# A change to a kernel

A Trainium2 kernel in raw Bass. Each change is traced through the code before it is run; then its result is given, and at the end why.

## The inputs

From the reference program:

~~~python
kernel_name = 'mk_cond_seq_d1_seqx_r2_a43de0'
~~~

The reference program's inputs, by name, type and shape:

~~~text
x: float32 [16, 512, 512]
cond_1024: float32 [16, 512]
mask_BxSxSx11_ik0: int32 [16, 512, 512, 11]
L0_cond_W_self: float32 [512, 1024]
L0_cond_b_self: float32 [512]
L0_cond_w_bias: float32 [11]
L0_cond_b_bias: float32 []
L0_cond_Wq: float32 [2, 512, 512]
L0_cond_bq: float32 [2, 512]
L0_cond_Wk: float32 [2, 512, 512]
L0_cond_bk: float32 [2, 512]
L0_cond_Wout: float32 [2, 16, 32, 512]
L0_cond_bout: float32 [2, 512]
~~~

## The kernel

This version passes the check below. Parts that the changes do not touch are left out, as marked.

~~~python
from contextlib import ExitStack
import concourse.bass as bass
import numpy as np
from concourse import mybir
F32 = mybir.dt.float32
F32R = mybir.dt.float32r
I32 = mybir.dt.int32
ALU = mybir.AluOpType
ACT = mybir.ActivationFunctionType
AX_X = mybir.AxisListType.X
P = 128
F = 512
FC = F // P
N = 512
T = N // P
M = 20
L = 11
H = 16
DH = F // H
D = 2
H4 = P // DH
HG = H // H4
GD = HG * D
BLK = H4 * M
S = GD * BLK
SH = S // 2
QG = HG * H4
MA = 16
MR = M - MA
WC = HG + 1
XL = 2
FL = 1
G2 = HG // 2
GU = FC * G2
LG = 3
VD = H4 + HG
NEG = -9000000000000000.0
SCALE = 1.0 / np.sqrt(DH)
def build(nc, B, a, out):
    KV = B * M
    VB_ROWS = (P // M) * M
    v_chunks = [(r, min(VB_ROWS, KV - r)) for r in range(0, KV, VB_ROWS)]
    with ExitStack() as ctx:
        def sb(name, shape, dt=F32, stack=ctx):
            return stack.enter_context(nc.sbuf_tensor(name, shape, dt))
        def sem(name):
            return ctx.enter_context(nc.semaphore(name))
        gen = ctx.enter_context(nc.psum_tensor("gen", [P, 2, 512], F32))
        aff = ctx.enter_context(nc.psum_tensor("aff", [P, 2, 2, 512], F32))
        tp = ctx.enter_context(nc.psum_tensor("tp", [P, 2, 512], F32))
        w1h, w1l = sb("w1h", [P, FC, F], F32R), sb("w1l", [P, FC, F], F32R)
        wq = sb("wq", [P, HG, D, F])
        ident = sb("ident", [P, P])
        wb = sb("wb", [P, L + 1])
        qb = sb("qb", [P, FC, B])
        bself = sb("bself", [P, FC])
        nz = sb("nz", [P, N])
# ... lines 58 to 73 stand in the diff
        ssum = sb("ssum", [P, T, D * QG])
        rcp = sb("rcp", [P, T, D * QG])
        xh, xl = sb("xh", [P, FC, N], F32R), sb("xl", [P, FC, N], F32R)
        def slots(*held):
            made = {}
            for k in range(max(len(h) for h in held)):
                with ExitStack() as own:
                    for n, h in enumerate(held):
                        name, shape, dt = h[min(k, len(h) - 1)]
                        made.setdefault(name, sb(name if k < len(h) else f"{name}_held{k}", shape, dt, own))
            return made
        weights, feats = [P, FC, D, F], [P, FC, KV]
        pro = slots(
            [("wself", [P, 2, FC, F], F32)],
            [("kvx", feats, F32), ("kvl", feats, F32R)],
            [("bqd", [P, GD, D * QG], F32)],
# ... lines 90 to 93 left out
            [("kvnz", [P, B, M], F32)],
            [("c4", [D * QG, B, M], F32)],
            [("qT", [P, FC, B], F32)],
# ... lines 97 to 101 left out
            [("bo", [P, D, HG], F32)])
        wkT, wkh, wkl, woT, woh, wol = (pro[n] for n in ("wkT", "wkh", "wkl", "woT", "woh", "wol"))
        kvx, kvh, kvl, kvnz, sfkvh, sfkvl = (pro[n] for n in ("kvx", "kvh", "kvl", "kvnz", "sfkvh", "sfkvl"))
        bqd, ones_r, c4, qT, bkc, bo = (pro[n] for n in ("bqd", "ones_r", "c4", "qT", "bkc", "bo"))
# ... lines 106 to 117 stand in the diff
        va = sb("va", [P, HG, 2, H4, DH], F32R)
        vr = sb("vr", [P, 2, H4, DH], F32R)
        kh_dram = nc.dram_tensor("kh_scratch", (P, B * GD * M), F32, kind="Internal").ap()
        c_dram = nc.dram_tensor("c_scratch", (B, S), F32, kind="Internal").ap()
        va_dram = nc.dram_tensor("va_scratch", (B, H4 * D, MA, HG * 2 * DH), F32, kind="Internal").ap()
        vr_dram = nc.dram_tensor("vr_scratch", (B, MR * H4 * D, HG, 2 * DH), F32, kind="Internal").ap()
        nz_dram = nc.dram_tensor("nz_scratch", (B, N), F32, kind="Internal").ap()
        s_small, s_q_in, s_w1, s_w2, s_kvx = sem("small_in"), sem("q_in"), sem("w1_in"), sem("w2_in"), sem("kvx_in")
        s_wk, s_wo, s_wq, s_id = sem("wk_in"), sem("wo_in"), sem("wq_in"), sem("ident_in")
        s_zero, s_w1h, s_w1l, s_kvh, s_kvl = sem("zeroed"), sem("w1_high"), sem("w1_low"), sem("kvx_high"), sem("kvx_low")
        s_wkh, s_wkl, s_woh, s_wol = sem("wk_high"), sem("wk_low"), sem("wo_high"), sem("wo_low")
        s_onesr, s_q, s_qb = sem("ones_set"), sem("q_ready"), sem("qb_done")
        s_kvs, s_kvnz, s_kvq = sem("kv_sums"), sem("kv_nonzero"), sem("kv_query")
        s_sfk, s_sfkf, s_sfkh, s_sfkl = sem("kv_feat"), sem("kv_feat_full"), sem("kv_feat_high"), sem("kv_feat_low")
        s_kp, s_k, s_cp, s_c4 = sem("k_ready"), sem("k_done"), sem("bqk_ready"), sem("bqk_done")
# ... lines 133 to 144 stand in the diff
        s_g, s_gh, s_gl = sem("g_ready"), sem("g_high_done"), sem("g_low_done")
        s_aff, s_z, s_mx = sem("scores_ready"), sem("z_done"), sem("max_done")
# ... lines 147 to 154 stand in the diff
        SMALL = 9
        U0 = HG
        KEYS = ((1, 3), (1, 3), (1, 3), (0, 1))
        def g_part(g, u):
# ... lines 159 to 164 left out
        def chunk(b, c):
            return b * WC + c
        def batches(eng, body):
            if B > 2:
                with eng.Fori(0, B // 2 - 1) as i:
                    for par in range(2):
                        body(i * 2 + par, par, i, 2)
            body(B - 2, 0, B // 2 - 1, 1)
# ... lines 173 to 180 stand in the diff
                sp.wait_ge(s_nzc, b + 1)
                sp.dma_start(nz_dram[bass.ds(b, 1)].rearrange("o (p t) -> p (o t)", p=P), nzc[:]).then_inc(s_nzst, 16)
            def load_nonzero(b):
                sp.wait_ge(s_nzst, b * 16 + 16)
                sp.dma_start(nz[:], nz_dram[bass.ds(b, 1)].to_broadcast([P, N])).then_inc(s_nzin, 16)
            def load_mask(b):
                sp.dma_start(msk[:].rearrange("p t d m l -> p t (d m l)"),
                             a["mask"][bass.ds(b, 1)].rearrange("o t p e -> p (o t) e")).then_inc(s_mskin, 16)
            def load_k(pair):
                sp.dma_start(khc[:].rearrange("p b g m -> p (b g m)"),
                             kh_dram[:, bass.ds(pair * (2 * GD * M), 2 * GD * M)]).then_inc(s_khin, 16)
            def load_c(b):
                sp.dma_start(cb[:], c_dram[bass.ds(b, 1)].to_broadcast([P, S])).then_inc(s_cin, 16)
            def load_v(b):
                own = va_dram[bass.ds(b, 1)].rearrange("o (h d) m (k e) -> h (o d m) k e", h=H4, e=DH)
                for h in range(H4):
                    r = h * D * MA
                    sp.dma_start(va[r:r + D * MA, :, :, h].rearrange("p g t e -> p (g t) e").bitcast(F32), own[h]).then_inc(s_vin, 16)
                for j in range(HG):
                    r = j * H4 * D * MR
                    sp.dma_start(vrc[r:r + H4 * D * MR].rearrange("p t e -> p (t e)"),
                                 vr_dram[bass.ds(b, 1), :, j].rearrange("o q e -> (o q) e")).then_inc(s_vin, 16)
# ... lines 203 to 207 left out
            for dst, src in ((bself, "bself"), (bkc, "bkc"), (bqc, "bqc"), (bqd, "heads"), (wb, "wb"), (bo, "bo"),
                             (pmask, "pmask")):
                sp.dma_start(dst[:], a[src]).then_inc(s_small, 16)
            sp.dma_start(ident[:], a["ident"]).then_inc(s_small, 16)
            sp.dma_start(wkT[:], a["wkT"]).then_inc(s_wk, 16)
# ... lines 213 to 220 stand in the diff
            sp.wait_ge(s_bqp, GD)
            load_nonzero(0)
            sp.wait_ge(s_k, GD)
            half = B * GD * M // 2
            for s in range(2):
                sp.dma_start(kh_dram[:, s * half:(s + 1) * half],
                             kh.rearrange("p b g m -> p (b g m)")[:, s * half:(s + 1) * half]).then_inc(s_out[s], 16)
            for s in range(2):
                sp.wait_ge(s_out[s], 16)
            load_k(0)
            sp.wait_ge(s_c4, 1)
            sp.dma_start(c_dram.rearrange("b (g m) -> g b m", g=D * QG), c4[:]).then_inc(s_cst, 16)
# ... lines 233 to 236 left out
            for c, (r, nr) in enumerate(v_chunks):
                sp.wait_ge(s_vlo, D * (c + 1))
                for i in range(nr // M):
                    sp.dma_start(va_dram[r // M + i].rearrange("q m e -> m q e"),
                                 vsb[i * M:i * M + MA].rearrange("p h d g t e -> p (h d) (g t e)")).then_inc(s_vst, 16)
                    sp.dma_start(vr_dram[r // M + i].rearrange("(m q) g e -> m q (g e)", m=MR),
# ... lines 243 to 251 stand in the diff
            sp.wait_ge(s_sfq, FC)
            load_nonzero(1)
            def batch(b, slot, i, ahead):
                if ahead == 2 and slot == 0:
                    sp.wait_ge(s_bd, i + 1)
                    load_k(i + 1)
                if ahead == 2:
                    sp.wait_ge(s_rsum, b * 2 + 4)
                    load_rows(b + 2, 0)
                if ahead >= 1:
# ... lines 262 to 284 stand in the diff
            def query():
                pe.wait_ge(s_q_in, 16)
                pe.wait_ge(s_w2, 16)
                for f in range(FC):
                    for c in range(FC):
                        mm = nc.tensor.matmul(gen[:, 0, f * B:(f + 1) * B], w2T[:, c, f * P:(f + 1) * P], qT[:, c, :],
                                              start=(c == 0), stop=(c == FC - 1))
                mm.then_inc(s_q, 1)
            def key_self_feat():
                pe.wait_ge(s_onesr, 1)
                for c in range(FC):
                    pe.wait_ge(s_kvl, c + 1)
                    nc.tensor.matmul(gen[:, 1, 0:KV], ones_r[:], kvh[:, c, :], start=(c == 0), stop=False)
                    mm = nc.tensor.matmul(gen[:, 1, 0:KV], ones_r[:], kvl[:, c, :], start=False, stop=(c == FC - 1))
                mm.then_inc(s_kvs, 1)
                for f in range(FC):
                    cols = slice(f * P, (f + 1) * P)
                    for c in range(FC):
                        if f == 0:
                            pe.wait_ge(s_w1l, c + 1)
                        mm = parts(aff[:, f // 2, f % 2, 0:KV], (w1h[:, c, cols], w1l[:, c, cols]), (kvh[:, c, :], kvl[:, c, :]),
                                   c == 0, c == FC - 1)
                    mm.then_inc(s_sfk, 1)
            def keys():
                for g in range(GD):
# ... lines 310 to 312 left out
                    for c in range(FC):
# ... lines 314 to 316 left out
                        mm = parts(gen[:, g % 2, 0:KV], (wkh[:, c, g % D, cols], wkl[:, c, g % D, cols]),
                                   (sfkvh[:, c, :], sfkvl[:, c, :]), c == 0, c == FC - 1)
                    mm.then_inc(s_kp, 1)
            def bias_products():
                pe.wait_ge(s_k, GD)
                pe.wait_ge(s_bqd, 1)
                for g in range(GD):
                    mm = nc.tensor.matmul(aff[0:D * QG, 0, 0, 0:KV].rearrange("h (b m) -> h b m", m=M), bqd[:, g, :], kh[:, :, g, :],
                                          start=(g == 0), stop=(g == GD - 1))
                mm.then_inc(s_cp, 1)
            def values(c, d):
# ... lines 328 to 331 left out
                for f in range(FC):
                    if n == 0:
                        pe.wait_ge(s_wol, f + 1)
                    mm = parts(tp[0:nr, d, :], (sfkvh[:, f, r:r + nr], sfkvl[:, f, r:r + nr]), (woh[:, f, d, :], wol[:, f, d, :]),
                               f == 0, f == FC - 1)
                mm.then_inc(s_vp, 1)
# ... lines 338 to 341 left out
                return nc.tensor.matmul(acc, ll, rh, start=False, stop=last)
            def self_feat(n, f, between=None):
                if f >= 2:
                    pe.wait_ge(s_sfq, n * FC + (f - 1))
# ... lines 346 to 355 stand in the diff
                    if between is not None and c in KEYS[f]:
                        key_products(between, 2 * f + KEYS[f].index(c))
            def key_products(pair, u, first=False):
                f, k = u // G2, u % G2
                if u == 0:
                    pe.wait_ge(s_bd, pair + 1)
                if u < 2 and not first:
                    pe.wait_ge(s_z, pair * (2 * T) - 1 + u)
                if u >= 2:
                    pe.wait_ge(s_gl, pair * GU + (u - 1))
                for hg in (2 * k, 2 * k + 1):
                    for d in range(D):
                        mm = nc.tensor.matmul(aff[:, k, hg % 2, 0:SH].rearrange("p (b h d m) -> p b h d m", b=2, h=H4, d=D)[:, :, :, d],
                                              wq[:, hg, d, f * P:(f + 1) * P], bd[:, hg * D + d], start=True, stop=True)
                mm.then_inc(s_g, 1)
            def scores(b, slot, pair):
                pe.wait_ge(s_sfl, b * FL + FL)
                pe.wait_ge(s_sfl2, b * (FC - FL) + (FC - FL))
                pe.wait_ge(s_gl, pair * GU + GU)
                for t in range(T):
                    if t < 2:
                        pe.wait_ge(s_u, b * HG + (2 * t + 2))
                    else:
                        pe.wait_ge(s_z, b * T + (t - 1))
                    for f in range(FC):
                        sh, sl = sfh[:, f, t * P:(t + 1) * P], sfl[:, f, t * P:(t + 1) * P]
                        for i, (s, g) in enumerate(((sh, gh), (sh, gl), (sl, gh))):
                            for half in range(2):
                                mm = nc.tensor.matmul(aff[:, t % 2, half, 0:SH], s, g[:, f, slot, half * SH:(half + 1) * SH],
                                                      start=(f == 0 and i == 0), stop=(f == FC - 1 and i == 2))
                    mm.then_inc(s_aff, 1)
            def transposes(b, slot, c):
                if c >= 2:
                    pe.wait_ge(s_wtl, chunk(b, c - 1))
# ... lines 390 to 396 stand in the diff
                pe.wait_ge(s_vr, b + 1)
                pe.wait_ge(s_wtl, chunk(b, 1))
                pe.wait_ge(s_z, b * T + T)
                if slot == 1 and pair is not None:
                    pe.wait_ge(s_gl, pair * GU + GU)
                for k, (t, w) in enumerate(((0, wth), (0, wtl), (1, wth))):
                    for j in range(HG):
                        r = slice(j * H4 * D * MR, (j + 1) * H4 * D * MR)
                        nc.tensor.matmul(pv_bank(j), vr[r, t].rearrange("p h e -> p (h e)"), w[r, 0, :], start=(k == 0), stop=False)
            def attend(b, j):
                pe.wait_ge(s_wtl, chunk(b, j + 2))
                mm = parts(pv_bank(j), tuple(va[:, j, t].rearrange("p h e -> p (h e)") for t in range(2)), (wth[:, j + 1, :], wtl[:, j + 1, :]), False, True)
                mm.then_inc(s_pv, 1)
# ... lines 410 to 431 left out
            def batch(b, slot, i, ahead):
                n = b + 1
                pair = i + 1 if ahead >= 1 and slot == 1 else None
                scores(b, slot, i)
                if ahead >= 1:
# ... lines 437 to 440 left out
                if ahead >= 1:
# ... lines 442 to 445 left out
                attend(b, 0)
                transposes(b, slot, 4)
                for j in range(1, HG):
                    attend(b, j)
# ... lines 450 to 458 stand in the diff
                last.then_inc(s_prod, 1)
            def sf_high(n, slot, f):
                act.wait_ge(s_sfq, n * FC + (f + 1))
                nc.scalar.activation(sfh[:, f, :], sff[slot][:, f, :], ACT.Copy).then_inc(s_sfh, 1)
            def k_blocks(pair):
                act.wait_ge(s_khin, pair * 16 + 16)
                for h in range(H4):
                    r = slice(h * DH, (h + 1) * DH)
                    last = nc.scalar.activation(bd[r, :, :, h, :], khc[r].rearrange("p b g m -> p g b m"), ACT.Copy)
                last.then_inc(s_bd, 1)
            def evict_g(pair, u):
                act.wait_ge(s_g, pair * GU + (u + 1))
                nc.scalar.activation(g_part(gh, u), g_bank(u), ACT.Copy).then_inc(s_gh, 1)
            def evict_wt(b, slot, c):
                act.wait_ge(s_tp, chunk(b, c + 1))
                nc.scalar.activation(wth[:, c, :], tp[:, chunk(slot, c) % 2, :], ACT.Copy).then_inc(s_wth, 1)
            def relu(b, slot, j):
                act.wait_ge(s_u, U0 + b * HG + (j + 1))
                nc.scalar.activation(sff[slot][:, j, :], sff[slot][:, j, :], ACT.Relu, bias=bosum[:, j:j + 1]).then_inc(s_relu, 1)
            def value_high(c, d):
# ... lines 479 to 482 left out
                if c > 0 and d == 0:
                    act.wait_ge(s_vst, 32 * (r // M))
                for g in range(HG):
                    hi = nc.scalar.activation(vsb[0:nr, :, d, g, 0, :].bitcast(F32R),
                                              tp[0:nr, d, g * P:(g + 1) * P].rearrange("p (h e) -> p h e", h=H4), ACT.Copy)
                hi.then_inc(s_vhi, 1)
            act.wait_ge(s_w1, 16)
            for c in range(FC):
                nc.scalar.activation(w1h[:, c], w1raw[:, c], ACT.Copy).then_inc(s_w1h, 1)
            act.wait_ge(s_kvx, 16)
            for c in range(FC):
                nc.scalar.activation(kvh[:, c], kvx[:, c], ACT.Copy).then_inc(s_kvh, 1)
            act.wait_ge(s_small, 16 * SMALL)
            act.wait_ge(s_wk, 16)
            for c in range(FC):
                nc.scalar.activation(wkh[:, c], wkT[:, c], ACT.Copy).then_inc(s_wkh, 1)
                act.wait_ge(s_sfkf, c + 1)
                nc.scalar.activation(sfkvh[:, c, :], sfkv[:, c].rearrange("p b m -> p (b m)"), ACT.Identity,
                                     bias=bself[:, c:c + 1]).then_inc(s_sfkh, 1)
            act.wait_ge(s_wo, 16)
# ... lines 503 to 510 stand in the diff
            value_high(0, 1)
            act.wait_ge(s_zero, 1)
            k_blocks(0)
            act.wait_ge(s_mskin, 16)
            act.wait_ge(s_bqp, GD)
            for g in range(LG):
                labels(0, range(g, L, LG))
# ... lines 518 to 532 left out
                evict_g(0, u)
            def batch(b, slot, i, ahead):
                n, other = b + 1, 1 - slot
                next_g = ahead >= 1 and slot == 1
# ... lines 537 to 556 stand in the diff
                    if ahead >= 1:
                        sf_high(n, other, f)
                    if next_g:
                        evict_g(i + 1, 2 * f + 1)
                evict_wt(b, slot, 0)
                evict_wt(b, slot, 1)
                if next_g:
                    evict_g(i + 1, GU - 2)
                    evict_g(i + 1, GU - 1)
                if ahead >= 1:
                    sf_high(n, other, FC - 1)
                for c in range(2, WC):
# ... lines 569 to 573 left out
        def _(dve):
            def row_sums(n, half, src, s_in, count):
                dve.wait_ge(s_in, count)
                nc.vector.tensor_reduce(rsum[:, 2 * half:2 * half + 2], src, AX_X, ALU.add).then_inc(s_rsum, 1)
# ... lines 578 to 581 left out
                nc.vector.tensor_scalar(nzc[:], rsum[:], 0.0, None, ALU.not_equal).then_inc(s_nzc, 1)
            def add_query(n, slot, f):
                if f == 0:
                    dve.wait_ge(s_nzin, n * 16 + 16)
# ... lines 586 to 594 stand in the diff
                                        ALU.subtract).then_inc(s_sfl, 1)
            def g_low(pair, u):
                dve.wait_ge(s_gh, pair * GU + (u + 1))
                nc.vector.tensor_tensor(g_part(gl, u), g_bank(u), g_part(gh, u).bitcast(F32), ALU.subtract).then_inc(s_gl, 1)
            def wt_low(b, slot, c):
                dve.wait_ge(s_wth, chunk(b, c + 1))
                nc.vector.tensor_tensor(wtl[:, c, :], tp[:, chunk(slot, c) % 2, :], wth[:, c, :].bitcast(F32),
                                        ALU.subtract).then_inc(s_wtl, 1)
            def add_sf(b, slot, j):
                dve.wait_ge(s_pv, b * HG + (j + 1))
                nc.vector.tensor_tensor(sff[slot][:, j, :], pv_bank(j), sff[slot][:, j, :], ALU.add).then_inc(s_u, 1)
# ... lines 606 to 631 stand in the diff
                r, nr = v_chunks[c]
                dve.wait_ge(s_vhi, c * D + d + 1)
                for g in range(HG):
                    lo = nc.vector.tensor_tensor(vsb[0:nr, :, d, g, 1, :].bitcast(F32R),
                                                 tp[0:nr, d, g * P:(g + 1) * P].rearrange("p (h e) -> p h e", h=H4),
                                                 vsb[0:nr, :, d, g, 0, :], ALU.subtract)
                lo.then_inc(s_vlo, 1)
            def key(g):
                dve.wait_ge(s_kp, g + 1)
                nc.vector.tensor_scalar(kh[:, :, g, :], gen[:, g % 2, 0:KV].rearrange("p (b m) -> p b m", m=M), bkc[:, g:g + 1], float(SCALE),
                                        ALU.add, ALU.mult).then_inc(s_k, 1)
            def query_bias(g):
                if g >= 3:
                    dve.wait_ge(s_bqp, g - 2)
                nc.vector.tensor_tensor_reduce(prod[:].rearrange("p t m l -> p (t m l)")[:, (g % 3) * F:(g % 3 + 1) * F],
                                               wq[:, g // D, g % D, :], nz[:], 1.0, bqc[:, g:g + 1],
                                               ALU.mult, ALU.add, bqp[:, g:g + 1]).then_inc(s_bqp, 1)
            nc.vector.memset(ones_r[:].bitcast(F32), 1.0).then_inc(s_onesr, 1)
            nc.vector.memset(bd[:], 0.0).then_inc(s_zero, 1)
            for c in range(FC):
                dve.wait_ge(s_w1h, c + 1)
                nc.vector.tensor_tensor(w1l[:, c], w1raw[:, c], w1h[:, c].bitcast(F32), ALU.subtract).then_inc(s_w1l, 1)
            for c in range(FC):
                dve.wait_ge(s_kvh, c + 1)
                nc.vector.tensor_tensor(kvl[:, c], kvx[:, c], kvh[:, c].bitcast(F32), ALU.subtract).then_inc(s_kvl, 1)
            dve.wait_ge(s_q, 1)
            dve.wait_ge(s_kvs, 1)
            nc.vector.tensor_copy(qb[:].rearrange("p c b -> p (c b)"), gen[:, 0, 0:FC * B]).then_inc(s_qb, 1)
# ... lines 660 to 662 left out
            for f in range(FC):
                nc.vector.tensor_tensor(sfkv[:, f], kvnz[:], qb[:, f, :].unsqueeze(2).to_broadcast([P, B, M]), ALU.mult).then_inc(s_kvq, 1)
            dve.wait_ge(s_small, 16 * SMALL)
            nc.vector.tensor_tensor(bosum[:], bo[:, 0], bo[:, 1], ALU.add).then_inc(s_bo, 1)
            dve.wait_ge(s_kvq, FC)
            for f in range(FC):
                whole = sfkv[:, f].rearrange("p b m -> p (b m)")
                dve.wait_ge(s_sfk, f + 1)
                nc.vector.tensor_tensor(whole, whole, aff[:, f // 2, f % 2, 0:KV], ALU.add).then_inc(s_sfkf, 1)
                dve.wait_ge(s_wkh, f + 1)
                nc.vector.tensor_tensor(wkl[:, f], wkT[:, f], wkh[:, f].bitcast(F32), ALU.subtract).then_inc(s_wkl, 1)
                dve.wait_ge(s_sfkh, f + 1)
                nc.vector.scalar_tensor_tensor(sfkvl[:, f, :], whole, bself[:, f:f + 1], sfkvh[:, f, :].bitcast(F32),
                                               ALU.add, ALU.subtract).then_inc(s_sfkl, 1)
            dve.wait_ge(s_bo, 1)
            nc.vector.tensor_tensor(bosum[:], bosum[:], bself[:], ALU.add).then_inc(s_bo, 1)
            dve.wait_ge(s_wq, 16)
            for g in range(GD):
# ... lines 681 to 684 left out
                else:
                    c = g - (GD - FC)
                    dve.wait_ge(s_woh, c + 1)
                    nc.vector.tensor_tensor(wol[:, c], woT[:, c], woh[:, c].bitcast(F32), ALU.subtract).then_inc(s_wol, 1)
                if g == FC - 1:
                    dve.wait_ge(s_bqp, GD)
                    nc.vector.tensor_tensor(bqd[:], bqd[:], bqp[:].unsqueeze(2).to_broadcast([P, GD, D * QG]), ALU.mult).then_inc(s_bqd, 1)
# ... lines 692 to 699 stand in the diff
            for h in range(2):
                dve.wait_ge(s_out[h], 16)
            add_query(0, 0, 0)
            add_query(0, 0, 1)
            label_mask(0)
            value_low(1, 0)
            g_low(0, 0)
            value_low(1, 1)
            g_low(0, 1)
            label_sum(0, 0)
            add_query(0, 0, 2)
            g_low(0, 2)
            label_sum(0, 1)
            label_bias(0)
            value_low(2, 0)
            g_low(0, 3)
            value_low(2, 1)
            g_low(0, 4)
            add_query(0, 0, 3)
            g_low(0, 5)
            sf_low(0, 0)
            row_sums(1, 1, xn[:], s_xnin, 32)
            nonzero(1, True)
            g_low(0, 6)
            g_low(0, 7)
            dve.wait_ge(s_bo, 2)
            nc.vector.memset(rcp[:, 0, 0:1], 0.0).then_inc(s_u, U0)
            def batch(b, slot, i, ahead):
                n, other = b + 1, 1 - slot
# ... lines 729 to 756 stand in the diff
                if next_g:
# ... lines 758 to 779 stand in the diff
                if ahead >= 1:
                    sf_low(n, other)
                wt_low(b, slot, 3)
                add_sf(b, slot, 0)
                wt_low(b, slot, 4)
                for j in range(1, HG):
                    add_sf(b, slot, j)
# ... lines 787 to 866 stand in the diff
    import concourse.bacc as bacc
    from concourse.bass_utils import run_bass_kernel_spmd
    f32 = np.float32
    B = x.shape[0]
# ... lines 871 to 877 left out
    ins["x"] = np.ascontiguousarray(x.reshape(B, N, FC, P).transpose(0, 3, 2, 1))
    ins["xn"] = np.ascontiguousarray(x.reshape(B, P, T, F))
    edges = np.stack([adj[:, :, :M, :], adj[:, :M].transpose(0, 2, 1, 3)], axis=2)
    ins["mask"] = np.ascontiguousarray(edges.reshape(B, T, P, D * M * L))
    ins["w1T"] = chunked(Ws[:, :F].T)
    ins["w2T"] = chunked(Ws[:, F:].T)
# ... lines 884 to 886 left out
    ins["qT"] = chunked(q.T)
    ins["bself"] = np.ascontiguousarray(bs.reshape(FC, P).T)
    ins["bself_row"] = np.ascontiguousarray(bs.reshape(1, F))
    ins["bo"] = np.ascontiguousarray(bo.reshape(D, HG, P).transpose(2, 0, 1))
    ins["kvx"] = np.ascontiguousarray(x[:, :M].reshape(B * M, FC, P).transpose(2, 1, 0))
    ins["bkc"] = np.ascontiguousarray(bk.reshape(D, HG, P).transpose(2, 1, 0).reshape(P, GD))
    ins["bqc"] = np.ascontiguousarray(bq.reshape(D, HG, P).transpose(2, 1, 0).reshape(P, GD))
    heads = np.zeros((H4, DH, HG, D, HG, H4, D), f32)
    for hg, d, h in np.ndindex(HG, D, H4):
        heads[h, :, hg, d, hg, h, d] = 1
    ins["heads"] = heads.reshape(P, GD, GD * H4)
    ins["wb"] = np.ascontiguousarray(np.broadcast_to(np.concatenate([wbias, bbias.reshape(1)]), (P, L + 1)))
    ins["ident"] = np.eye(P, dtype=f32)
    ins["pmask"] = np.tile(np.repeat(np.eye(H4, dtype=f32), D, axis=0), (HG * MR, 1))
# ... lines 901 to 904 left out
    out = nc.dram_tensor("out_y", (B, P, FC, N), F32, kind="ExternalOutput").ap()
    build(nc, B, aps, out)
    res = run_bass_kernel_spmd(nc, [{f"in_{n}": v for n, v in ins.items()}], core_ids=[0])
    y = res.results[0]["out_y"]
    return np.ascontiguousarray(y.transpose(0, 3, 2, 1).reshape(B, N, F))
~~~

## The check

Each version is built for the chip and then run in the instruction-level simulator with its race detector on. The run must end, and the outputs must be finite and agree with the reference within bounds. A version can fail by a data race, a semaphore race, a deadlock, NaN or inf, wrong values, a read of memory that it has not written, or a refusal by the build. The simulator fills memory that was never written with NaN and refuses most reads of bytes that still belong to an earlier tile. The race detector takes semaphore waits and drains, with what follows from them, as order. Queue order serves between TensorE's matmuls and transposes, except in the row-tile case below; on another engine it does not order a compute instruction's write after an earlier compute instruction's read, whatever the distance. It also counts as data races, when nothing orders them, two engines on one PSUM bank and 32-partition quadrant, reads included; two matmuls from different row tiles of one tiling mode into one bank and quadrant; and two Pool instructions in which different Q7 cores both read or both write the same 16 partitions, the cores being counted from each operand's start partition. A wait on an engine's compute instruction covers its earlier compute instructions. Most reads of SBUF or PSUM bytes last written under another tensor's name are refused, padding included.

## Change 1, to the kernel above

~~~diff
--- before.py
+++ after.py
@@ -58,16 +58,14 @@
         vrc, pmask = sb("vrc", [P, 2, DH]), sb("pmask", [P, H4])
         bosum = sb("bosum", [P, HG])
         bqc, bqp = sb("bqc", [P, GD]), sb("bqp", [P, GD])
-        x = [sb(f"x{s}", [P, FC, N]) for s in range(2)]
+        x = sb("x", [P, FC, N])
         xn = sb("xn", [P, 2, F])
         rsum, nzc = sb("rsum", [P, T]), sb("nzc", [P, T])
         bd = sb("bd", [P, GD, 2, H4, M])
         msk = sb("msk", [P, T, D, M, L], I32)
         prod = sb("prod", [P, T, D * M, L])
-        vb = sb("vb", [P, T, D, M])
-        cond = sb("cond", [P, T, D, M])
+        bx = sb("bx", [P, T, D, M])
         neg = sb("neg", [P, T, D, M])
-        bx = sb("bx", [P, T, D, M])
         cb = sb("cb", [P, S])
         khc = sb("khc", [P, 2, GD, M])
         mx = sb("mx", [P, T, D * QG])
@@ -106,12 +104,14 @@
         sfkv = pro["sfkv"][:].rearrange("p c d f -> p (c d f)")[:, 0:FC * KV].rearrange("p (c b m) -> p c b m", c=FC, b=B)
         w1raw, w2T = pro["wself"][:, 0], pro["wself"][:, 1]
         kh = pro["wself"][:].rearrange("p w c f -> p (w c f)")[:, 0:B * GD * M].rearrange("p (b g m) -> p b g m", b=B, g=GD)
-        xn0 = x[1][:]
-        vsb = x[1][:].rearrange("p c n -> p (c n)").rearrange("p (h d g t e) -> p h d g t e", h=H4, d=D, g=HG, t=2)
+        z1 = sb("z1", [P, T, S])
+        z1_flat = z1[:].rearrange("p t s -> p (t s)")[:, 0:FC * N]
+        xn0 = z1_flat.rearrange("p (t f) -> p t f", t=T)
+        vsb = z1_flat.rearrange("p (h d g t e) -> p h d g t e", h=H4, d=D, g=HG, t=2)
         sfh, sfl = sb("sfh", [P, FC, N], F32R), sb("sfl", [P, FC, N], F32R)
         sff = [sb("sff0", [P, FC, N])]
         gh, gl = sb("gh", [P, FC, 2, S], F32R), sb("gl", [P, FC, 2, S], F32R)
-        z = sb("z", [P, T, S])
+        z = [sb("z0", [P, T, S]), z1]
         zr = sb("zr", [P, T, P])
         sff.append(sb("sff1", [P, FC, N]))
         wth, wtl = sb("wth", [P, WC, N], F32R), sb("wtl", [P, WC, N], F32R)
@@ -133,12 +133,12 @@
         s_bqp, s_bqd = sem("bq_with_bself"), sem("bq_blocks")
         s_vp, s_vhi, s_vlo, s_bo = sem("v_ready"), sem("v_high_done"), sem("v_low_done"), sem("bout_sum")
         s_cst, s_vst = sem("bqk_stored"), sem("v_stored")
-        s_xin = [[sem(f"x{s}_in{c}") for c in range(FC)] for s in range(2)]
+        s_xin = sem("x_in")
         s_out = [sem("out_stored0"), sem("out_stored1")]
         s_mskin, s_khin, s_cin, s_vin = sem("mask_in"), sem("kh_in"), sem("bqk_in"), sem("v_in")
         s_xn0, s_xnin, s_rsum, s_nzc, s_nzst, s_nzin = (sem("rows0_in"), sem("rows_in"), sem("row_sums"), sem("nonzero_rows"), sem("nonzero_stored"),
                                                  sem("nonzero_in"))
-        s_xh, s_xl, s_xl2 = sem("x_high_done"), sem("x_low_done"), sem("x_low_done2")
+        s_xh, s_xl = sem("x_high_done"), sem("x_low_done")
         s_sf, s_sfq, s_sfh, s_sfl, s_sfl2 = (sem("sf_ready"), sem("sf_query_added"), sem("sf_high_done"), sem("sf_low_done"),
                                               sem("sf_low_done2"))
         s_bd = sem("k_blocks_done")
@@ -147,8 +147,8 @@
         s_sub, s_exp, s_sum, s_rcp, s_wr, s_w = (sem("shifted"), sem("exp_done"), sem("sum_done"),
                                            sem("recip_done"), sem("rest_weights_done"), sem("weights_done"))
         s_tp, s_wth, s_wtl = sem("transposed"), sem("wt_high_done"), sem("wt_low_done")
-        s_vz, s_vr, s_pv, s_u, s_relu, s_y = (sem("v_zeroed"), sem("v_rest_done"), sem("attn_ready"), sem("sum_sf_done"),
-                                        sem("relu_done"), sem("out_done"))
+        s_vz, s_vr, s_pv, s_u, s_relu, s_ya, s_y = (sem("v_zeroed"), sem("v_rest_done"), sem("attn_ready"), sem("sum_sf_done"),
+                                        sem("relu_done"), sem("x_added"), sem("out_done"))
         s_prod, s_vred, s_cond, s_neg, s_mk, s_bx = (sem("label_prod"), sem("label_sum"), sem("cond_done"),
                                                      sem("neg_done"), sem("label_bias_done"), sem("bias_done"))
         block = ctx.enter_context(nc.Block())
@@ -173,8 +173,8 @@
             body(B - 1, 1, B // 2 - 1, 0)
         @block.sync
         def _(sp):
-            def load_x(b, slot, c):
-                sp.dma_start(x[slot][:, c, :], a["x"][bass.ds(b, 1), :, c].rearrange("o p n -> p (o n)")).then_inc(s_xin[slot][c], 16)
+            def load_x(b):
+                sp.dma_start(x[:].rearrange("p c n -> p (c n)"), a["x"][bass.ds(b, 1)].rearrange("o p c n -> p (o c n)")).then_inc(s_xin, 16)
             def load_rows(b, half):
                 sp.dma_start(xn[:], a["xn"][bass.ds(b, 1), :, 2 * half:2 * half + 2].rearrange("o p t f -> p (o t) f")).then_inc(s_xnin, 16)
             def store_nonzero(b):
@@ -213,8 +213,7 @@
             sp.dma_start(wq[:], a["wq"]).then_inc(s_wq, 16)
             sp.dma_start(xn0, a["xn"][0]).then_inc(s_xn0, 16)
             sp.dma_start(woT[:], a["woT"]).then_inc(s_wo, 16)
-            for c in range(FC):
-                load_x(0, 0, c)
+            load_x(0)
             load_rows(1, 0)
             load_mask(0)
             store_nonzero(0)
@@ -243,9 +242,9 @@
                                  vsb[i * M + MA:i * M + M].rearrange("p h d g t e -> p (h d) (g t e)")).then_inc(s_vst, 16)
             sp.wait_ge(s_mk, 1)
             load_mask(1)
+            sp.wait_ge(s_xl, FC)
+            load_x(1)
             sp.wait_ge(s_vst, 32 * B)
-            for c in range(FC):
-                load_x(1, 1, c)
             sp.wait_ge(s_vz, 1)
             load_v(0)
             store_nonzero(1)
@@ -262,23 +261,27 @@
                     sp.wait_ge(s_bx, b * T + T)
                     load_c(b + 1)
                 if ahead == 2:
+                    sp.wait_ge(s_xl, b * FC + 2 * FC)
+                    load_x(b + 2)
                     sp.wait_ge(s_rsum, b * 2 + 5)
                     load_rows(b + 2, 1)
-                    store_nonzero(b + 2)
                     sp.wait_ge(s_mk, b + 2)
                     load_mask(b + 2)
+                    store_nonzero(b + 2)
                     sp.wait_ge(s_sfq, b * FC + 2 * FC)
                     load_nonzero(b + 2)
-                for j in range(HG):
-                    sp.wait_ge(s_y, b * HG + (j + 1))
-                    sp.dma_start(out[bass.ds(b, 1), :, j].rearrange("o p n -> p (o n)"), sff[slot][:, j, :]).then_inc(s_out[slot], 16)
-                    if ahead == 2:
-                        load_x(b + 2, slot, j)
                 if ahead >= 1:
                     sp.wait_ge(s_pv, b * HG + HG)
                     load_v(b + 1)
-                if ahead < 2:
-                    sp.wait_ge(s_out[slot], i * (16 * HG) + 16 * HG + 16)
+                    sp.wait_ge(s_ya, b * 16 + 16)
+                    sp.dma_start(out[bass.ds(b, 1)].rearrange("o p c n -> p (o c n)"),
+                                 sff[slot][:].rearrange("p c n -> p (c n)")).then_inc(s_out[slot], 16)
+                else:
+                    for j in range(HG):
+                        sp.wait_ge(s_y, j + 1)
+                        sp.dma_start(out[b, :, j], sff[slot][:, j, :]).then_inc(s_out[slot], 16)
+                    sp.wait_ge(s_out[0], (B // 2) * 16 + 16)
+                    sp.wait_ge(s_out[1], (B // 2 - 1) * 16 + HG * 16 + 16)
             batches(sp, batch)
         @block.tensor
         def _(pe):
@@ -346,10 +349,7 @@
                 cols = slice(f * P, (f + 1) * P)
                 for c in range(FC):
                     if f == 0:
-                        if c < XL:
-                            pe.wait_ge(s_xl, n * XL + (c + 1))
-                        else:
-                            pe.wait_ge(s_xl2, n * (FC - XL) + (c - XL + 1))
+                        pe.wait_ge(s_xl, n * FC + (c + 1))
                     mm = parts(gen[:, f % 2, :], (w1h[:, c, cols], w1l[:, c, cols]), (xh[:, c, :], xl[:, c, :]), c == 0, c == FC - 1)
                     if c == FC - 1:
                         mm.then_inc(s_sf, 1)
@@ -390,7 +390,7 @@
                 for t in range(T):
                     if c == 0:
                         pe.wait_ge(s_w, b * T + (t + 1))
-                    mm = nc.tensor.transpose(tp[:, chunk(slot, c) % 2, t * P:(t + 1) * P], zr[:, t, :] if c == 0 else z[:, t, (c - 1) * P:c * P],
+                    mm = nc.tensor.transpose(tp[:, chunk(slot, c) % 2, t * P:(t + 1) * P], zr[:, t, :] if c == 0 else z[slot][:, t, (c - 1) * P:c * P],
                                              ident[:])
                 mm.then_inc(s_tp, 1)
             def attend_rest(b, slot, pair):
@@ -450,9 +450,10 @@
             batches(pe, batch)
         @block.scalar
         def _(act):
-            def x_high(n, slot, i, c):
-                act.wait_ge(s_xin[slot][c], i * 16 + 16)
-                nc.scalar.activation(xh[:, c, :], x[slot][:, c, :], ACT.Copy).then_inc(s_xh, 1)
+            def x_high(n):
+                act.wait_ge(s_xin, n * 16 + 16)
+                for c in range(FC):
+                    nc.scalar.activation(xh[:, c, :], x[:, c, :], ACT.Copy).then_inc(s_xh, 1)
             def labels(n, some):
                 for l in some:
                     last = nc.scalar.activation(prod[:, :, :, l], msk[:, :, :, :, l].rearrange("p t d m -> p t (d m)"), ACT.Copy, scale=wb[:, l:l + 1])
@@ -503,8 +504,7 @@
             act.wait_ge(s_sfkl, FC)
             for c in range(FC):
                 nc.scalar.activation(woh[:, c], woT[:, c], ACT.Copy).then_inc(s_woh, 1)
-            for c in range(FC):
-                x_high(0, 0, 0, c)
+            x_high(0)
             act.wait_ge(s_cp, 1)
             nc.scalar.activation(c4[:].rearrange("h b m -> h (b m)"), aff[0:D * QG, 0, 0, 0:KV], ACT.Copy).then_inc(s_c4, 1)
             value_high(0, 0)
@@ -537,20 +537,16 @@
                 if next_g:
                     k_blocks(i + 1)
                 if ahead >= 1:
+                    act.wait_ge(s_sf, b * FC + FC)
+                    x_high(n)
                     act.wait_ge(s_mskin, n * 16 + 16)
                     act.wait_ge(s_vred, b * D + D)
                     labels(n, range(0, L, LG))
-                    act.wait_ge(s_sf, b * FC + FC)
-                    x_high(n, other, i + slot, 0)
-                    x_high(n, other, i + slot, 1)
                 for t in range(T):
                     act.wait_ge(s_sub, b * T + (t + 1))
-                    nc.scalar.activation(z[:, t, :], z[:, t, :], ACT.Exp).then_inc(s_exp, 1)
-                    if ahead >= 1 and t == 0:
-                        x_high(n, other, i + slot, 2)
-                        x_high(n, other, i + slot, 3)
-                    if ahead >= 1 and t in (1, 2):
-                        labels(n, range(t, L, LG))
+                    nc.scalar.activation(z[slot][:, t, :], z[slot][:, t, :], ACT.Exp).then_inc(s_exp, 1)
+                    if ahead >= 1 and t + 1 < LG:
+                        labels(n, range(t + 1, L, LG))
                 for f in range(FC - 1):
                     if next_g:
                         evict_g(i + 1, 2 * f)
@@ -586,9 +582,6 @@
                 dve.wait_ge(s_sf, n * FC + (f + 1))
                 nc.vector.scalar_tensor_tensor(sff[slot][:, f, :], nz[:], qb[:, f, bass.ds(n, 1)], gen[:, f % 2, :],
                                                ALU.mult, ALU.add).then_inc(s_sfq, 1)
-            def x_low(n, slot, c):
-                dve.wait_ge(s_xh, n * FC + (c + 1))
-                nc.vector.tensor_tensor(xl[:, c, :], x[slot][:, c, :], xh[:, c, :].bitcast(F32), ALU.subtract).then_inc(s_xl, 1)
             def sf_low(n, slot):
                 dve.wait_ge(s_sfh, n * FC + FC)
                 nc.vector.tensor_tensor(sfl[:, FC - 1, :], sff[slot][:, FC - 1, :], sfh[:, FC - 1, :].bitcast(F32),
@@ -606,26 +599,26 @@
             def label_sum(n, d):
                 if d == 0:
                     dve.wait_ge(s_prod, n * LG + LG)
-                nc.vector.tensor_reduce(vb[:, :, d, :], prod[:, :, d * M:(d + 1) * M], AX_X, ALU.add).then_inc(s_vred, 1)
+                nc.vector.tensor_reduce(bx[:, :, d, :], prod[:, :, d * M:(d + 1) * M], AX_X, ALU.add).then_inc(s_vred, 1)
             def label_mask(n):
                 dve.wait_ge(s_mskin, n * 16 + 16)
-                nc.vector.tensor_reduce(cond[:], msk[:], AX_X, ALU.add).then_inc(s_cond, 1)
+                nc.vector.tensor_reduce(neg[:], msk[:], AX_X, ALU.add).then_inc(s_cond, 1)
                 dve.wait_ge(s_cond, n + 1)
-                nc.vector.tensor_scalar(neg[:], cond[:], 0.0, NEG, ALU.is_le, ALU.mult).then_inc(s_neg, 1)
+                nc.vector.tensor_scalar(neg[:], neg[:], 0.0, NEG, ALU.is_le, ALU.mult).then_inc(s_neg, 1)
             def label_bias(n):
                 dve.wait_ge(s_vred, n * D + D)
                 dve.wait_ge(s_neg, n + 1)
-                nc.vector.scalar_tensor_tensor(bx[:], vb[:], wb[:, L:L + 1], neg[:], ALU.add, ALU.add).then_inc(s_mk, 1)
-            def shift(b, t):
+                nc.vector.scalar_tensor_tensor(bx[:], bx[:], wb[:, L:L + 1], neg[:], ALU.add, ALU.add).then_inc(s_mk, 1)
+            def shift(b, slot, t):
                 dve.wait_ge(s_aff, b * T + (t + 1))
                 dve.wait_ge(s_bx, b * T + (t + 1))
-                zt = z[:, t, :].rearrange("p (s e) -> p s e", s=2)
+                zt = z[slot][:, t, :].rearrange("p (s e) -> p s e", s=2)
                 nc.vector.tensor_tensor(zt, aff[:, t % 2, :, 0:SH], zt, ALU.add).then_inc(s_z, 1)
                 dve.wait_ge(s_z, b * T + (t + 1))
-                nc.vector.tensor_reduce(mx[:, t, :], z[:, t, :].rearrange("p (g m) -> p g m", m=M), AX_X, ALU.max).then_inc(s_mx, 1)
-            def total(b, t):
+                nc.vector.tensor_reduce(mx[:, t, :], z[slot][:, t, :].rearrange("p (g m) -> p g m", m=M), AX_X, ALU.max).then_inc(s_mx, 1)
+            def total(b, slot, t):
                 dve.wait_ge(s_exp, b * T + (t + 1))
-                nc.vector.tensor_reduce(ssum[:, t, :], z[:, t, :].rearrange("p (g m) -> p g m", m=M), AX_X, ALU.add).then_inc(s_sum, 1)
+                nc.vector.tensor_reduce(ssum[:, t, :], z[slot][:, t, :].rearrange("p (g m) -> p g m", m=M), AX_X, ALU.add).then_inc(s_sum, 1)
                 dve.wait_ge(s_sum, b * T + (t + 1))
                 nc.vector.reciprocal(rcp[:, t, :], ssum[:, t, :]).then_inc(s_rcp, 1)
             def value_low(c, d):
@@ -692,8 +685,6 @@
                     row_sums(0, 0, xn0[:, 0:2], s_xn0, 16)
                     row_sums(0, 1, xn0[:, 2:4], s_xn0, 16)
                     nonzero(0, False)
-            for c in range(XL):
-                x_low(0, 0, c)
             value_low(0, 0)
             value_low(0, 1)
             row_sums(1, 0, xn[:], s_xnin, 16)
@@ -729,28 +720,24 @@
                 next_g = ahead >= 1 and slot == 1
                 if ahead >= 1:
                     label_mask(n)
-                shift(b, 0)
-                shift(b, 1)
-                if ahead >= 1:
-                    x_low(n, other, 0)
-                    x_low(n, other, 1)
-                total(b, 0)
-                shift(b, 2)
-                total(b, 1)
-                shift(b, 3)
-                total(b, 2)
-                if ahead == 2:
-                    row_sums(b + 2, 0, xn[:], s_xnin, b * 32 + 48)
-                if ahead >= 1:
-                    dve.wait_ge(s_out[other], (i + slot) * (16 * HG) + 16)
+                shift(b, slot, 0)
+                shift(b, slot, 1)
+                total(b, slot, 0)
+                shift(b, slot, 2)
+                total(b, slot, 1)
+                shift(b, slot, 3)
+                total(b, slot, 2)
                 if next_g:
                     g_low(i + 1, 0)
                 if ahead >= 1:
+                    dve.wait_ge(s_out[other], (i + slot) * 16 + 16)
                     add_query(n, other, 0)
-                total(b, 3)
+                total(b, slot, 3)
                 if next_g:
                     g_low(i + 1, 1)
                     g_low(i + 1, 2)
+                if ahead == 2:
+                    row_sums(b + 2, 0, xn[:], s_xnin, b * 32 + 48)
                 if ahead >= 1:
                     add_query(n, other, 1)
                     label_sum(n, 0)
@@ -758,22 +745,21 @@
                     g_low(i + 1, 3)
                     g_low(i + 1, 4)
                 if ahead >= 1:
+                    label_sum(n, 1)
+                    label_bias(n)
                     add_query(n, other, 2)
                 if next_g:
                     g_low(i + 1, 5)
                 wt_low(b, slot, 0)
                 wt_low(b, slot, 1)
+                if next_g:
+                    g_low(i + 1, 6)
                 if ahead == 2:
                     row_sums(b + 2, 1, xn[:], s_xnin, b * 32 + 64)
                 if next_g:
-                    g_low(i + 1, 6)
-                if ahead >= 1:
-                    label_sum(n, 1)
-                    label_bias(n)
+                    g_low(i + 1, 7)
                 if ahead == 2:
                     nonzero(b + 2, True)
-                if next_g:
-                    g_low(i + 1, 7)
                 if ahead >= 1:
                     add_query(n, other, FC - 1)
                 wt_low(b, slot, 2)
@@ -787,80 +773,89 @@
             batches(dve, batch)
         @block.gpsimd
         def _(pool):
-            def x_low(n, slot, c):
+            def x_low(n, c):
                 pool.wait_ge(s_xh, n * FC + (c + 1))
-                nc.gpsimd.tensor_tensor(xl[:, c, :], x[slot][:, c, :], xh[:, c, :].bitcast(F32), ALU.subtract).then_inc(s_xl2, 1)
+                nc.gpsimd.tensor_tensor(xl[:, c, :], x[:, c, :], xh[:, c, :].bitcast(F32), ALU.subtract).then_inc(s_xl, 1)
             def sf_low(n, slot, f):
                 pool.wait_ge(s_sfh, n * FC + (f + 1))
                 nc.gpsimd.tensor_tensor(sfl[:, f, :], sff[slot][:, f, :], sfh[:, f, :].bitcast(F32), ALU.subtract).then_inc(s_sfl2, 1)
-            def bias(n, t):
+            def bias(n, slot, t):
                 nc.gpsimd.tensor_tensor(
-                    z[:, t, :].rearrange("p (q e) -> p q e", q=QG), cb[:].rearrange("p (q e) -> p q e", q=QG),
+                    z[slot][:, t, :].rearrange("p (q e) -> p q e", q=QG), cb[:].rearrange("p (q e) -> p q e", q=QG),
                     bx[:, t].rearrange("p d m -> p (d m)").unsqueeze(1).to_broadcast([P, QG, D * M]), ALU.add).then_inc(s_bx, 1)
             def heads(v, t, m):
                 return v[:, t, :].unsqueeze(2).to_broadcast([P, D * QG, m])
-            def zt(t):
-                return z[:, t, :].rearrange("p (g m) -> p g m", m=M)
-            def sub_max(b, t):
+            def zt(slot, t):
+                return z[slot][:, t, :].rearrange("p (g m) -> p g m", m=M)
+            def sub_max(b, slot, t):
                 pool.wait_ge(s_mx, b * T + (t + 1))
-                nc.gpsimd.tensor_tensor(zt(t), zt(t), heads(mx, t, M), ALU.subtract).then_inc(s_sub, 1)
-            def normalise_rest(b, t):
+                nc.gpsimd.tensor_tensor(zt(slot, t), zt(slot, t), heads(mx, t, M), ALU.subtract).then_inc(s_sub, 1)
+            def normalise_rest(b, slot, t):
                 pool.wait_ge(s_rcp, b * T + (t + 1))
                 nc.gpsimd.tensor_tensor(zr[:, t, :].rearrange("p (j m q) -> p j q m", j=HG, m=MR),
-                                        z[:, t, :].rearrange("p (j q m) -> p j q m", j=HG, m=M)[:, :, :, MA:],
+                                        z[slot][:, t, :].rearrange("p (j q m) -> p j q m", j=HG, m=M)[:, :, :, MA:],
                                         rcp[:, t, :].rearrange("p (j q) -> p j q", j=HG).unsqueeze(3).to_broadcast([P, HG, H4 * D, MR]),
                                         ALU.mult).then_inc(s_wr, 1)
-            def normalise(b, t):
+            def normalise(b, slot, t):
                 pool.wait_ge(s_wr, b * T + (t + 1))
-                nc.gpsimd.tensor_tensor(z[:, t, 0:HG * P].rearrange("p (g m) -> p g m", m=MA), zt(t)[:, :, 0:MA], heads(rcp, t, MA),
-                                        ALU.mult).then_inc(s_w, 1)
+                nc.gpsimd.tensor_tensor(z[slot][:, t, 0:HG * P].rearrange("p (g m) -> p g m", m=MA), zt(slot, t)[:, :, 0:MA],
+                                        heads(rcp, t, MA), ALU.mult).then_inc(s_w, 1)
             def value_rest(b):
                 pool.wait_ge(s_vin, b * (16 * VD) + 16 * VD)
                 nc.gpsimd.tensor_tensor(vr[:], vrc[:].unsqueeze(2).to_broadcast([P, 2, H4, DH]),
                                         pmask[:].unsqueeze(1).unsqueeze(3).to_broadcast([P, 2, H4, DH]), ALU.mult).then_inc(s_vr, 1)
+            def add_x(b, slot):
+                pool.wait_ge(s_relu, b * HG + HG)
+                nc.gpsimd.dma_start(sff[slot][:].rearrange("p c n -> p (c n)"), a["x"][bass.ds(b, 1)].rearrange("o p c n -> p (o c n)"),
+                                    accum_op=ALU.add).then_inc(s_ya, 16)
+            for c in range(FC):
+                x_low(0, c)
             pool.wait_ge(s_k, GD)
             pool.wait_ge(s_bo, 2)
             nc.gpsimd.memset(va[:].bitcast(F32), 0.0).then_inc(s_vz, 1)
-            for c in range(XL, FC):
-                x_low(0, 0, c)
+            sf_low(0, 0, 0)
+            sf_low(0, 0, 1)
             pool.wait_ge(s_mk, 1)
             pool.wait_ge(s_cin, 16)
             pool.wait_ge(s_vp, D * len(v_chunks))
-            bias(0, 0)
-            bias(0, 1)
-            for f in range(FC - FL):
-                sf_low(0, 0, f)
+            bias(0, 0, 0)
+            bias(0, 0, 1)
+            sf_low(0, 0, 2)
+            bias(0, 0, 2)
+            bias(0, 0, 3)
             def batch(b, slot, i, ahead):
-                n = b + 1
-                sub_max(b, 0)
-                bias(b, 2)
-                sub_max(b, 1)
-                if ahead >= 1:
-                    for c in range(XL, FC):
-                        x_low(n, 1 - slot, c)
-                normalise_rest(b, 0)
-                bias(b, 3)
-                normalise(b, 0)
-                normalise_rest(b, 1)
-                sub_max(b, 2)
-                normalise(b, 1)
+                n, other = b + 1, 1 - slot
+                if ahead >= 1:
+                    x_low(n, 0)
+                    x_low(n, 1)
+                sub_max(b, slot, 0)
+                if ahead >= 1:
+                    x_low(n, 2)
+                sub_max(b, slot, 1)
+                normalise_rest(b, slot, 0)
+                if ahead >= 1:
+                    x_low(n, 3)
+                normalise(b, slot, 0)
+                sub_max(b, slot, 2)
+                normalise_rest(b, slot, 1)
                 value_rest(b)
-                sub_max(b, 3)
+                normalise(b, slot, 1)
+                sub_max(b, slot, 3)
                 for t in range(2, T):
-                    normalise_rest(b, t)
-                    normalise(b, t)
+                    normalise_rest(b, slot, t)
+                    normalise(b, slot, t)
                 if ahead >= 1:
                     for f in range(FC - FL):
-                        sf_low(n, 1 - slot, f)
-                for j in range(HG):
-                    pool.wait_ge(s_relu, b * HG + (j + 1))
-                    nc.gpsimd.tensor_tensor(sff[slot][:, j, :], sff[slot][:, j, :], x[slot][:, j, :], ALU.add).then_inc(s_y, 1)
-                    if ahead >= 1 and j % 2 == 1:
-                        if j == 1:
-                            pool.wait_ge(s_mk, n + 1)
-                            pool.wait_ge(s_cin, n * 16 + 16)
-                            pool.wait_ge(s_tp, chunk(b, WC))
-                        bias(n, j // 2)
+                        sf_low(n, other, f)
+                    pool.wait_ge(s_mk, n + 1)
+                    pool.wait_ge(s_cin, n * 16 + 16)
+                    for t in range(T):
+                        bias(n, other, t)
+                    add_x(b, slot)
+                else:
+                    for j in range(HG):
+                        pool.wait_ge(s_relu, b * HG + (j + 1))
+                        nc.gpsimd.tensor_tensor(sff[slot][:, j, :], sff[slot][:, j, :], x[:, j, :], ALU.add).then_inc(s_y, 1)
             batches(pool, batch)
 def kernel(x, cond_1024, mask_BxSxSx11_ik0, L0_cond_W_self, L0_cond_b_self, L0_cond_w_bias, L0_cond_b_bias,
            L0_cond_Wq, L0_cond_bq, L0_cond_Wk, L0_cond_bk, L0_cond_Wout, L0_cond_bout):
~~~

### Trace

**Step 1. Inventory, in diff order.**
- Tensors: `x` becomes one buffer. `vb` and `cond` go; `bx` and `neg` hold their values.
- `z1` `[P, T, S]` is allocated after `slots(...)` and before `sfh`. `xn0` and `vsb` become views of it, and `z` becomes `[z0, z1]`.
- Semaphores: one `s_xin`, `s_xl2` gone, `s_ya` new.
- SP: whole-batch `load_x`. `load_x(1)` waits `s_xl >= FC`, and `load_x(b+2)` waits `s_xl`. The output store waits `s_ya`, with a tail on `s_y`.
- PE: `self_feat` waits on `s_xl` in place of `s_xl` and `s_xl2`; transposes read `z[slot]`.
- ACT: `x_high(n)` does four chunks, and the labels are shifted.
- DVE: `x_low` removed, `shift`/`total` take a slot, `s_out` counts change, and `label_sum`/`label_bias` move.
- Pool: all of `x_low`; `bias` for the next batch goes to the other slot; `add_x` is an accumulating DMA.

**Step 2. Is the space enough?** T=4, S=640, GD=8, WC=5. Three value chunks of 120 rows mean an even B from 14 to 18; take B=16.
- Bytes per partition up to `xl`: w1h/w1l 16384, wq 16384, ident 512, wb 48, qb 256, bself 16, nz 2048, vrc 256, pmask and bosum 32, bqc/bqp 64, x 8192, xn 4096, rsum/nzc 32, bd 5120, msk 7040, prod 7040, bx/neg 1280, cb 2560, khc 1280, mx/ssum/rcp 1536, xh/xl 16384. The sum is 90560.
- After that: z1 10240, sfh/sfl 16384, sff0 8192, gh/gl 40960, z0 10240, zr 2048, sff1 8192, wth/wtl 20480, va 4096, vr 1024. The sum is 121856.
- The total is 212416 plus about 100 of rounding. The Trainium skill's SBUF page puts usable space at about 208 KiB per partition, which is 212992. It fits narrowly, provided the prologue tensors share bytes with the later ones.

**Step 3. Where does `z1` lie?** `slots` allocates each prologue layer under `with ExitStack() as own`, and leaving the block releases it. The first column is `("wself", [P, 2, FC, F])`, 16384 bytes, allocated right after `xl`.
- In the old code the next tensors allocated after the release were `sfh` and `sfl`, 8192 each, exactly over `wself`. The old waits fit that: DVE waits `s_out[h] >= 16` (kh stored) before the first `add_query`, which leads to the writes of `sfh`.
- In the new code `z1` is the first allocation after the release, so its 10240 bytes start where `wself` started.
- `w1raw = pro["wself"][:, 0]` is bytes 0 to 8191 of it, and `kh` is bytes 0 to 10239 at B=16. Could both sets be placed separately? Only about 122,200 bytes remain past `xl`, and the later tensors take 121856. No room is left.

**Step 4. Who uses those bytes early?** `xn0` is `z1_flat` with 2048 floats, the same 8192 bytes as `w1raw`.
- SP issues `sp.dma_start(xn0, a["xn"][0])` after the `wkT` and `wq` loads, with no printed wait between them.
- ACT reads the bytes in `nc.scalar.activation(w1h[:, c], w1raw[:, c], ACT.Copy)`, and DVE reads `w1raw[:, c]` for `w1l`. They signal `s_w1h` and `s_w1l`, and no printed SP line before the `xn0` load waits on either.
- Does the queue order the two DMAs? The Trainium skill's DMA page says two DMAs are not ordered by sharing an engine or queue; only the completion semaphore orders them. The `w1` load itself is in omitted lines, but the engine reads are printed. The write of `xn0` is unordered with those reads. Previously `xn0` lay in `x[1]`, outside the shared region.

**Step 5. Does a second collision exist?** `vsb` is also in `z1`, over `kh`.
- SP reads `kh` for `kh_dram` after `s_k >= GD`, signalling `s_out[s]`.
- ACT's `value_high(0, 0)` writes `vsb` after `act.wait_ge(s_cp, 1)` and the `c4` copy. `s_cp` follows from `s_k` and `s_bqd` and covers PE's reads of `kh`, not the DMA's. No printed ACT wait names `s_out` there; the first lines of `value_high` are left out, but the old layout needed no such wait. This is a probable second race on the same bytes.
- `xn0` against `kh`: the row sums feed `nz`, which feeds the later bias work. That pair does not alter the verdict.

**Step 6. Is `load_x(b+2)` safe in a single `x`?** It waits `s_xl >= (b+2)*FC`, when all of batch b+1 is subtracted; each subtraction waited `s_xh`, so ACT's reads are covered too. The last load is for B-1, which the tail adds from `x[:, j, :]`. Sound.

**Step 7. Can two `add_x` increments meet one `s_ya` wait?** `add_x(b+1)` waits `s_relu`, which follows `add_sf(b+1)` on DVE. Before that, DVE batch b+1 waits `s_out[other]` for the store of b, which itself waited `s_ya`. So only one is in flight.
- Threshold: b=0 asks `s_out[1] >= 16` (kh), b=1 asks `s_out[0] >= 32`, and b=2 asks `s_out[1] >= 32`. These agree with one 16 per store. The tail's final waits are (B/2)*16+16, and (B/2-1)*16+64+16 for four chunk stores.
- An accumulating DMA must come from GpSimd; it does, with fp32 on both sides.

**Step 8. `bx` and `neg` reuse.** For b=0, `label_sum(1, 0)` writes `bx` in batch 0. The earlier Pool reads by `bias(0, ..)` are covered through `shift`'s `s_bx` waits, up to 4. `neg` is rewritten in `label_mask(n)`, whose last reader `label_bias` signalled `s_mk`; SP waits that before `load_mask(n)`, and DVE waits `s_mskin`. Closed.

**Step 9. Overwriting `z[slot]`.** `bias(n, other)` in batch b writes the buffer last read by the transposes of b-1. Pool's `s_mk >= n+1` and `s_relu`-side waits come later than those transposes: DVE's `add_query` in batch b waits the store of b-1, then signals toward `s_mk`. For n=1, `s_cin` follows SP's `s_vst >= 32*B`, so the stored values have left. Ordered.

**Step 10. Weighing.** The steady-state counting holds. The new placement of `z1` puts the first-rows load on `w1raw` with no order against ACT's and DVE's reads, on every schedule, and `vsb` then lies on `kh` during its store. Timing may keep the values right, since `wkT` and `wq` move first, but the detector goes by waits. A refusal for a foreign name's bytes is second in line. The forecast is a data race on the shared SBUF bytes.

Verdict before the run: it fails with a data race (chance of passing: 14 in 100).

### Result

The version failed with a data race.

~~~text
RaceCondition: Single-core race (core 0)
WRITE(z1) without proper synchronization with prior op WRITE(wself) that updates w1_in to 16, but this WRITE only waited on w1_in >= 0. Both are SDMA packets (numbered per (queue, engine) ring, over the whole run, in the order their producers registered them): prior is packets on HWDGE queue of SP (qSPDynamicHW) engines 0,1,2,3,4,5,6,7,8,9,10,11,12,13,14,15 (#2 on engine 0); current is packets on HWDGE queue of SP (qSPDynamicHW) engines 0,1,2,3,4,5,6,7,8,9,10,11,12,13,14,15 (#15 on engine 0): same ring (engine 0), but no packet from #2 up to (not including) #15 carries DMB or WB, and a bit on  [cut]
Prior Instruction I-54 :  SP DMACopy out=[dt.float32@wself_set:[[4096, 128], [1, 2048]]] in=[dt.float32@in_w1T_set:[[2048, 128], [1, 2048]]] queue=qSPDynamicHW mode=Copy oob_is_err=True cce_op=AluOpType.bypass single_packet=False ant_dge_precooked=True  update:S[w1_in]+=16
Current Instruction I-67 :  SP DMACopy out=[dt.float32@z1_set:[[2560, 128], [1, 2048]]] in=[dt.float32@in_xn_set:[[2048, 128], [1, 2048]]] queue=qSPDynamicHW mode=Copy oob_is_err=True cce_op=AluOpType.bypass single_packet=False ant_dge_precooked=True  update:S[rows0_in]+=16
~~~

## Trying a fix

Steps 3 and 4 found it: I-67 writes `z1` (the `xn0` load, `rows0_in`) over `wself`, loaded by I-54 with `w1_in`, without a wait; the message is cut. Placing `z1` last also clears step 5's `kh` and leaves the other tensors where they lay.

~~~diff
--- before.py
+++ after.py
@@ -105,12 +105,8 @@
         w1raw, w2T = pro["wself"][:, 0], pro["wself"][:, 1]
         kh = pro["wself"][:].rearrange("p w c f -> p (w c f)")[:, 0:B * GD * M].rearrange("p (b g m) -> p b g m", b=B, g=GD)
-        z1 = sb("z1", [P, T, S])
-        z1_flat = z1[:].rearrange("p t s -> p (t s)")[:, 0:FC * N]
-        xn0 = z1_flat.rearrange("p (t f) -> p t f", t=T)
-        vsb = z1_flat.rearrange("p (h d g t e) -> p h d g t e", h=H4, d=D, g=HG, t=2)
         sfh, sfl = sb("sfh", [P, FC, N], F32R), sb("sfl", [P, FC, N], F32R)
         sff = [sb("sff0", [P, FC, N])]
         gh, gl = sb("gh", [P, FC, 2, S], F32R), sb("gl", [P, FC, 2, S], F32R)
-        z = [sb("z0", [P, T, S]), z1]
+        z0 = sb("z0", [P, T, S])
         zr = sb("zr", [P, T, P])
         sff.append(sb("sff1", [P, FC, N]))
@@ -118,4 +114,9 @@
         va = sb("va", [P, HG, 2, H4, DH], F32R)
         vr = sb("vr", [P, 2, H4, DH], F32R)
+        z1 = sb("z1", [P, T, S])
+        z = [z0, z1]
+        z1_flat = z1[:].rearrange("p t s -> p (t s)")[:, 0:FC * N]
+        xn0 = z1_flat.rearrange("p (t f) -> p t f", t=T)
+        vsb = z1_flat.rearrange("p (h d g t e) -> p h d g t e", h=H4, d=D, g=HG, t=2)
         kh_dram = nc.dram_tensor("kh_scratch", (P, B * GD * M), F32, kind="Internal").ap()
         c_dram = nc.dram_tensor("c_scratch", (B, S), F32, kind="Internal").ap()
~~~

At B=16, `z1` starts 111616 bytes past `xl`. The prologue likely ends near 106800, inside `va`, whose memset waits for `s_k` and `s_bo`; the left-out slots make this an estimate. The space total is unchanged and already built. The first `bias` into `z1` follows `s_vst` through `s_cin`. What remains is a hidden fault in the new single `x`, `add_x` or moved waits; the counts recounted there hold. Chance of passing: 82 in 100.

The patched version passed the check.

The pass confirms that the placement removes the reported race. The patch cures the fault and gives up no part of the change; the version was not run on a chip. "leaves the other tensors where they lay" is false against the failing version: `sfh` through `vr` move down by 10240 bytes, to their old offsets past `xl`. The prologue's end was a guess at left-out lines. Waits instead would have to guard at least `w1raw` and `kh`, and would not be enough alone: `key` begins writing `kh` on the bytes of `xn0` before `row_sums` reads them.

## Why change 1 failed

Bytes released by a scoped allocation and taken again need an order between their old and new users. The Trainium skill's DMA page says that a shared queue does not order a DMA after an earlier DMA's write, as here; a wait on the earlier one's completion semaphore does. Before the change, `xn0` and `vsb` lay in `x[1]`, outside the shared bytes, and `sfh` and `sfl` took the place, first written after DVE's waits on `s_out`.

A chip is exposed too: the rows may land before ACT and DVE have read `w1raw`, giving wrong weights. How often is not run.

The trace in hindsight. Steps 3 and 4 decided it. The message names a pair of DMA writes; the trace asked about that pair and then stressed the reads of `w1raw`, unordered as well.

Step 5 is false in "the row sums feed `nz`, which feeds the later bias work". `query_bias` uses `nz` before `load_nonzero(0)`, which waits `s_bqp` at `GD`; the row-sum values feed `add_query`. It thus passed lightly over `key` writing `kh` on the bytes of `xn0`.

Step 5's race of `vsb` with the `kh` store rests partly on left-out lines, and no run showed it; the patched version takes `z1` off `kh`. B=16 follows from the listed shape of `x` and `B = x.shape[0]`; the sums 90560, 121856 and 212416 recount correctly. The patched version's pass supports steps 6 to 9 in the simulator.

To carry over. When a tensor comes to lie on bytes that scoped buffers released, work out whose bytes it takes, and look for an order, by waits or what follows from them, between the old buffer's last writes and reads on each engine or queue and the new tensor's first writes, by DMA or by an engine.
